# A change to a kernel

A Trainium2 kernel in raw Bass. Each change is traced through the code before it is run; then its result is given, and at the end why.

## The inputs

From the reference program:

~~~python
kernel_name = 'mk_macaron_d1_jaxref_r8_e97e4c'
~~~

The reference program's inputs, by name, type and shape:

~~~text
L0_attn_x: float32 [4, 256, 256]
L0_attn_Wq: float32 [256, 256]
L0_attn_Wk: float32 [256, 16]
L0_attn_Wv: float32 [256, 16]
L0_attn_Wo: float32 [256, 256]
L0_attn_bo: float32 [256]
L0_ffn_gate_weight: float32 [32, 256]
L0_ffn_gate_up_proj: float32 [32, 192, 256]
L0_ffn_down_proj: float32 [32, 256, 96]
L0_ffn_similarity: float32 [32, 32]
~~~

## The kernel

This version passes the check below. Parts that the changes do not touch are left out, as marked.

~~~python
import concourse.bass as bass
from concourse import mybir
from contextlib import ExitStack
P = 128
B, T, C = 4, 256, 256
NT = B * T // P
BT = T // P
KC = C // P
E, F = 32, 96
TOP, PRIM = 8, 4
SEC = TOP - PRIM
H, D = 16, 16
HB = P // D
EG = 4
G = E // EG
GC = EG * 2 * F
HC = GC // 2
FC = EG * F // P
RB = GC // P
STEPS = RB // 2 + FC
BIG = -1.0e30
EPS = 1e-5
HP = H // 2
HG = 4
VC = 3 * D + 1
SHIFT = 8.0
SMS = H // 4 + H // 2
MOVES = 3 * (H // HB)
PHASE = G * BT
ALL = 2 * B * PHASE
GU_BANKS = 3
JOBS_OF = {"GW": 1, "LNc": 1, "R1a": 1, "R1t": 1, "R2a": 1, "R2b0": 1, "R2b1": 1, "QK": 2, "SMT": 1,
           "OU1": 1, "OU2": 1, "PREP": 1} | {f"PS{w}": 2 for w in range(HP)} | {f"SM{m}": 1 for m in range(SMS)}
SPLIT = ("GW", "LNc", "QK", "PREP", "SMT")
PARTS = 4
LN = (("LNa", 0), ("LNb", 3), ("LNc", 6))
ROUTE = (("R1a", 9), ("R1t", 12), ("R1b", 15), ("R1c", 18), ("R2a", 21), ("R2b0", 24), ("R2b1", 25), ("R2c", 27), ("R2d", 30))
SM_AT, SM_EVERY, PS_AT = 22, 2, 57
ATTEND = ((("QK", 10),) + tuple((f"SM{m}", SM_AT + SM_EVERY * m) for m in range(SMS)) + (("SMT", SM_AT + SM_EVERY * SMS),)
          + tuple((f"PV{w}", PS_AT + PARTS * (w + 1)) for w in range(HP)) + tuple((f"PS{w}", PS_AT + PARTS * w) for w in range(HP))
          + tuple((f"OUn{i}", PS_AT + PARTS * 2 * (i + 1)) for i in range(H // HG))
          + (("OU1", PS_AT + PARTS * HP + 2), ("OU2", PS_AT + PARTS * HP + 5)))
AGAIN = PS_AT + PARTS * HP + 8
FIRST_ROUTER = {1: 4, 2: 36, 3: 92}
PREP_PARTS = (0, 1, 3)
def make_schedule():
    before = [("LNa", 0), ("GW", 0), ("LNb", 0), ("LNc", 0), ("R1a", 0), ("R1t", 0), ("R1b", 0), ("PREP", 0),
              ("R1c", 0), ("R2a", 0), ("R2b0", 0), ("R2b1", 0), ("PREP", 1), ("R2c", 0), ("PREP", 2), ("R2d", 0)]
    after = {0: [("PREP", 3), ("PREP", 4)], 1: [("PREP", 5)]}
    for b, start in FIRST_ROUTER.items():
        for name, off in LN + ROUTE:
            after.setdefault(start + off, []).append((name, b))
    for b in range(B):
        start = PARTS * (PHASE * (b + 1) + 2) - 1
        for name, off in LN:
            after.setdefault(start + off, []).append((name, B + b))
            after.setdefault(start + AGAIN + off, []).append((name, 2 * B + b))
        for name, off in ATTEND:
            after.setdefault(start + off, []).append((name, b))
        for name, off in ROUTE:
            after.setdefault(start + AGAIN + off, []).append((name, B + b))
    per_slot = len(PREP_PARTS)
    for m in range(STEPS * (G - 1)):
        after.setdefault(PARTS * (m // per_slot) + PREP_PARTS[m % per_slot], []).append(("PREP", STEPS + m))
    return before, after
BEFORE, AFTER = make_schedule()
TANH_SLOTS = {part // PARTS for part in AFTER for name, _ in AFTER[part] if name[0:2] == "PS"}
PLAIN = (max(AFTER) // PARTS // BT + 1) * BT
ORDER = BEFORE + [step for part in sorted(AFTER) for step in AFTER[part]]
def buffer_users(names):
    users = [step for step in ORDER if step[0] in names]
    return dict(zip(users[1:], users))
WORK_BEFORE = buffer_users(("LNb", "LNc", "QK", "R2b0", "R2b1", "R2d", "OU1", "OU2"))
for partner, name in (("LNb", "LNc"), ("OU1", "OU2")):
    assert all(before[0] == partner for step, before in WORK_BEFORE.items() if step[0] == name)
for chain in (("LNa", "LNb", "LNc"), ("R1a", "R1t", "R1b", "R1c", "R2a", "R2b0", "R2b1", "R2c", "R2d")):
    assert all(before[0] == chain[chain.index(step[0]) - 1] for step, before in buffer_users(chain).items())
def number_jobs():
    job, copy, seq, jobs, copies, seen = {}, {}, {}, 0, 0, {}
    for step in ORDER:
        for i in range(JOBS_OF.get(step[0], 0)):
            job[step, i] = jobs
            jobs += 1
        if step[0] in SPLIT:
            copy[step] = copies
            copies += 1
        seq[step] = seen.get(step[0], 0)
        seen[step[0]] = seq[step] + 1
    return job, copy, seq
JOB, COPY, SEQ = number_jobs()
def phase_of(u):
    return u // PHASE % B, u % PHASE // BT, u % BT
def macaron(nc, x_in, wq, wk, wv, wo, bo, gate_w, gate_up, down, sim, out):
    f32, f32r, u32 = mybir.dt.float32, mybir.dt.float32r, mybir.dt.uint32
    bf16, f16 = mybir.dt.bfloat16, mybir.dt.float16
    ALU, ACT, AX = mybir.AluOpType, mybir.ActivationFunctionType, mybir.AxisListType.X
# ... lines 97 to 100 left out
    q_dram = nc.dram_tensor("q_dram", (B, 2, P, H // HB, T), f32, kind="Internal").ap()
    with ExitStack() as ctx:
        def sb(name, shape, dt, stack=ctx):
            return stack.enter_context(nc.sbuf_tensor(name, shape, dt))
        def sem(name):
            return ctx.enter_context(nc.semaphore(name))
        x = sb("x", [P, NT, C], f32)
        xt_hi = sb("xt_hi", [P, KC, B * T], f32r)
        xt_lo = sb("xt_lo", [P, KC, B * T], f32r)
# ... lines 110 to 116 left out
        cw = sb("cw", [P, NT, E], f32)
        with ExitStack() as first_phase:
            raw_gu = sb("raw_gu", [P, RB, C], f32, first_phase)
            raw_d = sb("raw_d", [P, KC, EG, F], f32, first_phase)
        qs = sb("qs", [P, H, T], f32r)
        probs = sb("probs", [P, 3 * T], f32)
        p_hi, p_lo = sb("p_hi", [P, 3 * T], f16), sb("p_lo", [P, 3 * T], f16)
        work = sb("work", [P, 2, 2 * T], f32)
        xn = work[:, 0, :].rearrange("p (i c) -> p i c", i=BT)
        attn_t, prod = xn, work[:, 0, :]
        q_hi, q_lo = work[:, 0, :].bitcast(f32r), work[:, 1, :].bitcast(f32r)
        wq_hi, wq_lo = sb("wq_hi", [P, KC, C], f32r), sb("wq_lo", [P, KC, C], f32r)
        wk_hi, wk_lo = sb("wk_hi", [P, KC, 7 * D], f32r), sb("wk_lo", [P, KC, 7 * D], f32r)
        wv_hi, wv_lo = sb("wv_hi", [P, KC, D], f32r), sb("wv_lo", [P, KC, D], f32r)
        wo_sb = sb("wo_sb", [P, KC, C], f32)
        rows_ = sb("rows_", [33, C + P], f32)
        neg_hi = rows_[0:H, 0:T].bitcast(f32r)
        bo_row, ones_row = rows_[32:33, 0:C], rows_[32:33, C:C + P]
        ks = sb("ks", [P, T], f32r)
        v_raw = sb("v_raw", [P, BT, D], f32)
        v3 = sb("v3", [P, 2, BT, VC], bf16)
        neg_max = sb("neg_max", [P, BT, H], f32)
        attn = sb("attn", [P, BT, C], f32)
        neg_lo = attn[0:H, 0, 0:T].bitcast(f32r)
        rsum, summed = sb("rsum", [P, BT, HG], f32), sb("summed", [P, BT, HG, D], f32)
        ident = sb("ident", [P, P], f32)
        ident_b = sb("ident_b", [P, P], bf16)
        hide_q = sb("hide_q", [P, P], bf16)
        hide_k = sb("hide_k", [P, P], bf16)
        iota = sb("iota", [P, E], f32)
# ... lines 147 to 163 left out
        def bank(name):
            return ctx.enter_context(nc.psum_tensor(name, [P, 512], f32))
        gu_banks = [bank(f"gu{i}") for i in range(GU_BANKS)]
        tr_bank, dn_bank, pv_bank = bank("tr"), bank("dn"), bank("pv")
        job_banks = [bank("job0"), bank("job1")]
        gu_banks.append(job_banks[0])
        pv = pv_bank[:, 0:BT * HG * VC].rearrange("p (i h d) -> p i h d", i=BT, h=HG)
        x_loaded = [sem(f"x_loaded{b}") for b in range(B)]
        gate_loaded, sim_loaded = sem("gate_loaded"), sem("sim_loaded")
        raw_loaded, wo_loaded = sem("raw_loaded"), sem("wo_loaded")
        gu_loaded, d_loaded = sem("gu_loaded"), sem("d_loaded")
        q_out, q_moved, max_moved, out_stored = sem("q_out"), sem("q_moved"), sem("max_moved"), sem("out_stored")
        pool_chain, sim_cleared = sem("pool_chain"), sem("sim_cleared")
        ident_ready, consts_ready, attn_w_ready = sem("ident_ready"), sem("consts_ready"), sem("attn_w_ready")
        dve_chain = sem("dve_chain")
        job_filled = sem("job_filled")
        job_copied = sem("job_copied")
        job_drained = [sem("job_drained0"), sem("job_drained1")]
        var_ready, rstd_ready, xn_ready = sem("var_ready"), sem("rstd_ready"), sem("xn_ready")
        router_exp, onehot_ready, cw_ready = sem("router_exp"), sem("onehot_ready"), sem("cw_ready")
        p_hi_ready, p_ready, v_ready = sem("p_hi_ready"), sem("p_ready"), sem("v_ready")
        probs_used, pv_read = sem("probs_used"), sem("pv_read")
        gu_done, gate_done = sem("gu_done"), sem("gate_done")
        h_ready = sem("h_ready")
        tr_done, ht_hi_ready, ht_ready = sem("tr_done"), sem("ht_hi_ready"), sem("ht_ready")
        dn_done, x_added = sem("dn_done"), sem("x_added")
        block = ctx.enter_context(nc.Block())
        def base(b):
            return 64 * (b % 2)
        def filled(eng, step, i=0):
            eng.wait_ge(job_filled, JOB[step, i] + 1)
        def drained(eng, step, i=0):
            j = JOB[step, i]
            eng.wait_ge(job_drained[j % 2], j // 2 + 1)
        def job_bank(step, i=0):
            return job_banks[JOB[step, i] % 2][:, :]
        def drained_sem(step, i=0):
            return job_drained[JOB[step, i] % 2]
        def prep_parts(s, bank_):
            if s < RB // 2:
                return [(raw_gu[:, 2 * s + r, k * P:(k + 1) * P], bank_[:, (k * 2 + r) * P:(k * 2 + r + 1) * P])
                        for k in range(KC) for r in range(2)]
            j = s - RB // 2
            flat = raw_d[:, :, :, :].rearrange("p k e f -> p k (e f)")
            return [(flat[:, k, j * P:(j + 1) * P], bank_[:, k * P:(k + 1) * P]) for k in range(KC)]
        def prep_out(w_gu, w_d, s, bank_):
            g, s = s // STEPS, s % STEPS
            if s < RB // 2:
                return (w_gu[:, g, :, 2 * s * P:2 * (s + 1) * P],
                        bank_[:, 0:4 * P].rearrange("p (k n) -> p k n", k=KC))
            return w_d[:, g, s - RB // 2, :], bank_[:, 0:KC * P]
        def sm_chunk(m):
            return (0, 4 * m, 4, P) if m < H // 4 else (1, 2 * (m - H // 4), 2, T)
        def work_free(eng, me):
            prev = WORK_BEFORE.get(me)
            if prev is None:
                return
            name, n = prev
            if name in ("LNc", "OU2"):
                filled(eng, prev)
            elif name in ("R2b0", "R2b1"):
                drained(eng, prev)
            elif name == "R2d":
                eng.wait_ge(cw_ready, n + 1)
            elif name == "QK":
                eng.wait_ge(q_out, 32 * (n + 1))
        def walk(part, step, plain_group, last):
            def slot(u, loop):
                for q in range(PARTS):
                    part(q, u, *phase_of(u), loop)
                    for name, n in AFTER.get(PARTS * u + q, ()):
                        step(name, n)
# ... lines 236 to 250 left out
        def _(sp):
            for b in range(B):
                sp.dma_start(x[:, BT * b:BT * (b + 1), :], x_rows[:, BT * b:BT * (b + 1), :]).then_inc(x_loaded[b], 16)
                if b == 0:
                    sp.wait_ge(sim_cleared, 1)
                    for n in range(SEC):
                        sp.dma_start(sim_bd[n * E:(n + 1) * E, n * E:(n + 1) * E], sim).then_inc(sim_loaded, 16)
                    sp.dma_start(raw_gu[:], gate_up_rows[0]).then_inc(gu_loaded, 16)
                    for k in range(KC):
                        sp.dma_start(raw_d[:, k], down_rows[0, k]).then_inc(d_loaded, 16)
            sp.dma_start(bo_row, bo.rearrange("(a c) -> a c", a=1)).then_inc(wo_loaded, 16)
            sp.dma_start(wo_sb[:], wo.rearrange("(k p) n -> p k n", p=P)).then_inc(wo_loaded, 16)
            sp.dma_start(probs[:, 0:KC * C].rearrange("p (k n) -> p k n", k=KC),
                         wq.rearrange("(k p) n -> p k n", p=P)).then_inc(raw_loaded, 16)
            raw_kv = probs[:, KC * C:KC * (C + 2 * D)].rearrange("p (k n) -> p k n", k=KC)
            sp.dma_start(raw_kv[:, :, 0:D], wk.rearrange("(k p) n -> p k n", p=P)).then_inc(raw_loaded, 16)
            sp.dma_start(raw_kv[:, :, D:2 * D], wv.rearrange("(k p) n -> p k n", p=P)).then_inc(raw_loaded, 16)
            for g in range(1, G):
                filled(sp, ("PREP", (g - 1) * STEPS + RB // 2 - 1))
                sp.dma_start(raw_gu[:], gate_up_rows[g]).then_inc(gu_loaded, 16)
                filled(sp, ("PREP", g * STEPS - 1))
                for k in range(KC):
                    sp.dma_start(raw_d[:, k], down_rows[g, k]).then_inc(d_loaded, 16)
            for b in range(B):
                drained(sp, ("QK", b), 0)
                if b == 0:
                    filled(sp, ("PREP", G * STEPS - 1))
                if b >= 2:
                    sp.wait_ge(probs_used, HP * (b - 1))
                for m, part in enumerate((q_hi, q_lo)):
                    sp.dma_start(q_dram[b, m].rearrange("p a t -> p (a t)"), part.bitcast(f32)).then_inc(q_out, 16)
                sp.wait_ge(q_out, 32 * (b + 1))
                for row, m in ((0, 0), (D, 1), (2 * D, 0)):
                    for blk in range(H // HB):
                        sp.dma_start(qs[base(b) + row:base(b) + row + D, blk * HB:(blk + 1) * HB, :].bitcast(f32),
                                     q_dram[b, m, :, blk, :].rearrange("(h d) t -> d h t", d=D)).then_inc(q_moved, 16)
                drained(sp, ("SMT", b))
                for m, part in enumerate((neg_hi, neg_lo)):
                    row = base(b) + 3 * D + m
                    sp.dma_start(qs[row:row + 1, :, :].bitcast(f32), part.bitcast(f32)).then_inc(max_moved, 16)
            for t in range(NT):
                b, i = t // BT, t % BT
                sp.wait_ge(x_added, PHASE * (B + b + 1) - BT + i + 1)
                sp.dma_start(out_rows[:, t, :], x[:, t, :]).then_inc(out_stored, 16)
            sp.wait_ge(out_stored, 16 * NT)
        @block.gpsimd
        def _(pool):
            steps = [0]
            def link(ins):
                steps[0] += 1
                ins.then_inc(pool_chain, 1)
                pool.wait_ge(pool_chain, steps[0])
            def rsqrt(n):
                pool.wait_ge(var_ready, n + 1)
                nc.gpsimd.tensor_tensor(rstd[:], var_eps[:], minus_half[:], ALU.pow).then_inc(rstd_ready, 1)
            nc.gpsimd.memset(sim_bd[:], 0.0).then_inc(sim_cleared, 1)
            link(nc.gpsimd.memset(ident[:], 0.0))
            link(nc.gpsimd.memset(minus_half[:], -0.5))
            link(nc.gpsimd.affine_select(out=ident[:], in_=ident[:], compare_op=ALU.not_equal, fill=1.0,
                                         base=0, pattern=[[-1, P]], channel_multiplier=1))
            nc.gpsimd.tensor_copy(ident_b[:], ident[:]).then_inc(ident_ready, 1)
            link(nc.gpsimd.iota(iota[:], pattern=[[1, E]], base=0, channel_multiplier=0,
                                allow_small_or_imprecise_dtypes=True))
# ... lines 314 to 316 left out
            rsqrt(0)
            pool.wait_ge(sim_loaded, 16 * SEC)
            nc.gpsimd.affine_select(out=sim_bd[:], in_=sim_bd[:], compare_op=ALU.not_equal, fill=1.0,
                                    base=0, pattern=[[-1, P]], channel_multiplier=1).then_inc(consts_ready, 1)
            link(nc.gpsimd.memset(hide_q[:], 0.0))
            link(nc.gpsimd.affine_select(out=hide_q[:], in_=hide_q[:], compare_op=ALU.is_ge, fill=BIG,
                                         base=0, pattern=[[1, P]], channel_multiplier=-1))
            link(nc.gpsimd.memset(hide_k[:], 0.0))
            link(nc.gpsimd.affine_select(out=hide_k[:], in_=hide_k[:], compare_op=ALU.is_ge, fill=BIG,
                                         base=0, pattern=[[-1, P]], channel_multiplier=1))
            link(nc.gpsimd.memset(v3[:, :, :, 3 * D:VC], 1.0))
            link(nc.gpsimd.memset(ks[32:64, :].bitcast(f32), 1.0))
            link(nc.gpsimd.memset(ks[96:128, :].bitcast(f32), 1.0))
            pool.wait_ge(raw_loaded, 16 * 3)
            link(nc.gpsimd.memset(wk_hi[:].bitcast(f32), 0.0))
            link(nc.gpsimd.memset(wk_lo[:].bitcast(f32), 0.0))
            raw = probs[:, 0:KC * C].rearrange("p (k n) -> p k n", k=KC)
            raw_kv = probs[:, KC * C:KC * (C + 2 * D)].rearrange("p (k n) -> p k n", k=KC)
            link(nc.gpsimd.tensor_copy(wq_hi[:], raw))
            link(nc.gpsimd.tensor_tensor(wq_lo[:], raw, wq_hi[:].bitcast(f32), ALU.subtract))
            link(nc.gpsimd.tensor_copy(wv_hi[:], raw_kv[:, :, D:2 * D]))
            link(nc.gpsimd.tensor_tensor(wv_lo[:], raw_kv[:, :, D:2 * D], wv_hi[:].bitcast(f32), ALU.subtract))
            for n in (0, 1, 2, 4, 5, 6):
                cols = slice(n * D, (n + 1) * D)
                link(nc.gpsimd.tensor_copy(wk_hi[:, :, cols], raw_kv[:, :, 0:D]))
                last = nc.gpsimd.tensor_tensor(wk_lo[:, :, cols], raw_kv[:, :, 0:D],
                                               wk_hi[:, :, cols].bitcast(f32), ALU.subtract)
                if n == 6:
                    last.then_inc(attn_w_ready, 1)
                else:
                    link(last)
            def split_v(n):
                drained(pool, ("QK", n), 1)
                if n >= 2:
                    pool.wait_ge(probs_used, HP * (n - 1))
                a, b, c = (v3[:, n % 2, :, m * D:(m + 1) * D] for m in range(3))
                link(nc.gpsimd.tensor_copy(a, v_raw[:]))
                link(nc.gpsimd.tensor_tensor(v_raw[:], v_raw[:], a, ALU.subtract))
                link(nc.gpsimd.tensor_copy(b, v_raw[:]))
                nc.gpsimd.tensor_tensor(c, v_raw[:], b, ALU.subtract).then_inc(v_ready, 1)
            def rest_of_probs(m):
                pool.wait_ge(p_hi_ready, m + 1)
                if m >= 1:
                    pool.wait_ge(probs_used, m)
                nc.gpsimd.tensor_tensor(p_lo[:], probs[:], p_hi[:], ALU.subtract).then_inc(p_ready, 1)
            for name, n in ORDER[1:]:
                if name == "LNa":
                    rsqrt(SEQ[name, n])
                elif name[0:2] == "PS":
                    rest_of_probs(HP * n + int(name[2:]))
                elif name == "QK":
                    split_v(n)
        @block.scalar
        def _(act):
            def copy(out_, in_, scale=1.0):
                return nc.scalar.activation(out_, in_, ACT.Copy, scale=scale)
            act.dma_start(attn[0:E, 0, :], gate_w).then_inc(gate_loaded, 16)
            def step(name, n):
                me = (name, n)
                if name == "PREP":
                    filled(act, me)
                    o, i = prep_out(wgu_hi, wd_hi, n, job_bank(me))
                    copy(o, i).then_inc(job_copied, 1)
                elif name == "GW":
                    filled(act, me)
                    copy(gw_hi[:].rearrange("p k e -> p (k e)"), job_bank(me)[:, 0:KC * E]).then_inc(job_copied, 1)
                elif name == "LNc":
                    filled(act, me)
                    cols = slice(T * (n % B), T * (n % B + 1))
                    copy(xt_hi[:, :, cols], job_bank(me).rearrange("p (k n) -> p k n", k=KC)).then_inc(job_copied, 1)
                elif name == "R1a":
                    filled(act, me)
                    if n >= 1:
                        filled(act, ("R2b1", n - 1))
                    copy(logits_t, job_bank(me)[0:E, 0:T]).then_inc(drained_sem(me), 1)
                elif name == "R1t":
                    drained(act, me)
                    nc.scalar.activation(pr[:], pr[:], ACT.Exp).then_inc(router_exp, 1)
                elif name == "R2a":
                    filled(act, me)
                    copy(onehot_t[:], job_bank(me)[:, 0:P].bitcast(bf16).rearrange("p (i n) -> p i n", i=BT))\
                        .then_inc(drained_sem(me), 1)
                elif name == "QK":
                    filled(act, me, 0)
                    work_free(act, me)
                    copy(q_hi, job_bank(me, 0), scale=D ** -0.5).then_inc(job_copied, 1)
                elif name == "SMT":
                    filled(act, me)
                    if n >= 1:
                        act.wait_ge(max_moved, 32 * n)
                    nc.scalar.activation(neg_hi, job_bank(me)[0:H, 0:T], ACT.Copy, bias=SHIFT).then_inc(job_copied, 1)
                elif name[0:2] == "PS":
                    w = int(name[2:])
                    if n == 0 and w == 0:
                        act.wait_ge(attn_w_ready, 1)
                    for half, (lo, hi) in enumerate(((0, 2 * T), (2 * T, 3 * T))):
                        filled(act, me, half)
                        if half == 0 and HP * n + w >= 1:
                            act.wait_ge(p_ready, HP * n + w)
                        nc.scalar.activation(probs[:, lo:hi], job_bank(me, half)[:, 0:hi - lo], ACT.Exp)\
                            .then_inc(drained_sem(me, half), 1)
                    for half in range(2):
                        drained(act, me, half)
                    if HP * n + w >= 1:
                        act.wait_ge(probs_used, HP * n + w)
                    copy(p_hi[:], probs[:]).then_inc(p_hi_ready, 1)
                elif name == "OU1":
                    filled(act, me)
                    work_free(act, me)
                    copy(attn_t, job_bank(me).rearrange("p (i n) -> p i n", i=BT)).then_inc(drained_sem(me), 1)
            def gate(a, u, i, loop):
                act.wait_ge(gu_done, u * 2 + a + 1)
                if a == 0 and not (isinstance(u, int) and u < 2):
                    act.wait_ge(tr_done, u - 1)
                src = gu_banks[(2 * i + a) if loop else (2 * u + a) % GU_BANKS]
                gate_cols = src[:, 0:HC].rearrange("p (e n) -> p e n", e=2)[:, :, 0:F]
                if isinstance(u, int) and u in TANH_SLOTS:
                    nc.scalar.activation(h[:, i, 2 * a:2 * a + 2, :], gate_cols, ACT.Tanh, scale=0.5).then_inc(gate_done, 1)
                else:
                    nc.scalar.activation(h[:, i, 2 * a:2 * a + 2, :], gate_cols, ACT.Silu).then_inc(gate_done, 1)
            def keep_hi(u, i):
                act.wait_ge(tr_done, u + 1)
                if not (isinstance(u, int) and u < 2):
                    act.wait_ge(dn_done, u - 1)
                copy(ht_hi[:, i, :], tr_bank[:, 0:FC * P]).then_inc(ht_hi_ready, 1)
            def part(q, u, b, g, i, loop):
                if q < 2:
                    gate(q, u, i, loop)
                elif q == 2 and not (isinstance(u, int) and u < 1):
                    keep_hi(u - 1, 1 - i)
            def plain_group(u0, b, g0):
                with act.Fori(g0, G) as g:
                    for i in range(BT):
                        for q in range(PARTS):
                            part(q, g * BT + (u0 + i), b, g, i, True)
            walk(part, step, plain_group, lambda: keep_hi(ALL - 1, 1))
        @block.vector
        def _(dve):
            steps = [0]
            V = nc.vector
            def link(ins):
                steps[0] += 1
                ins.then_inc(dve_chain, 1)
                dve.wait_ge(dve_chain, steps[0])
            four = [P, BT, SEC, PRIM]
            def choose(n, b, oh, w8):
                link(V.tensor_reduce(best[:], cand[:], AX, ALU.max))
                link(V.tensor_tensor(pick[:], cand[:], best[:, :, :, None].to_broadcast(four), ALU.is_equal))
                link(V.tensor_tensor(pick[:], pick[:], rank[:, None, None, :].to_broadcast(four), ALU.mult))
                V.tensor_scalar(best[:], best[:], 0.5, None, ALU.is_ge)
                link(V.tensor_reduce(gain[:], pick[:], AX, ALU.max))
                V.tensor_tensor(moved[:], best[:], w8[:, :, PRIM:TOP], ALU.mult)
                link(V.tensor_tensor(pick[:], pick[:], gain[:, :, :, None].to_broadcast(four), ALU.is_equal))
                V.tensor_tensor(slot_w[:, :, PRIM:TOP], w8[:, :, PRIM:TOP], moved[:], ALU.subtract)
                link(V.tensor_tensor(pick[:], pick[:], moved[:, :, :, None].to_broadcast(four), ALU.mult))
                link(V.tensor_reduce(gain[:], pick[:].rearrange("p i j k -> p i k j"), AX, ALU.add))
                link(V.tensor_tensor(slot_w[:, :, 0:PRIM], w8[:, :, 0:PRIM], gain[:], ALU.add))
            def compare(me, i, oh):
                prod4 = prod.rearrange("p (j k e) -> p j k e", j=SEC, k=PRIM)
                rows = job_bank(me)[:, 0:P].rearrange("p (j e) -> p j e", j=SEC)
                V.tensor_tensor(prod4, rows[:, :, None, :].to_broadcast([P, SEC, PRIM, E]),
                                oh[:, i, None, 0:PRIM, :].to_broadcast([P, SEC, PRIM, E]), ALU.mult)\
                    .then_inc(drained_sem(me), 1)
                drained(dve, me)
                link(V.tensor_reduce(cand[:, i], prod4, AX, ALU.add))
            def step(name, n):
                me = (name, n)
                b, oh, w8 = n % B, onehot[:], top[:]
                if name == "PREP":
                    dve.wait_ge(job_copied, COPY[me] + 1)
                    o, i = prep_out(wgu_lo, wd_lo, n, job_bank(me))
                    o_hi, _ = prep_out(wgu_hi, wd_hi, n, job_bank(me))
                    V.tensor_tensor(o, i, o_hi.bitcast(f32), ALU.subtract).then_inc(drained_sem(me), 1)
                elif name == "GW":
                    dve.wait_ge(job_copied, COPY[me] + 1)
                    V.tensor_tensor(gw_lo[:].rearrange("p k e -> p (k e)"), job_bank(me)[:, 0:KC * E],
                                    gw_hi[:].rearrange("p k e -> p (k e)").bitcast(f32), ALU.subtract)\
                        .then_inc(drained_sem(me), 1)
                elif name == "LNa":
                    if n < B:
# ... lines 497 to 515 left out
                elif name == "LNc":
                    dve.wait_ge(job_copied, COPY[me] + 1)
                    cols = slice(T * b, T * (b + 1))
                    V.tensor_tensor(xt_lo[:, :, cols], job_bank(me).rearrange("p (k n) -> p k n", k=KC),
                                    xt_hi[:, :, cols].bitcast(f32), ALU.subtract).then_inc(drained_sem(me), 1)
                    drained(dve, me)
                elif name == "R1t":
# ... lines 523 to 525 left out
                    V.tensor_tensor(pr[:], logits, pmax[:, :, None].to_broadcast([P, BT, E]), ALU.subtract)\
                        .then_inc(drained_sem(me), 1)
                elif name == "R1b":
                    dve.wait_ge(router_exp, n + 1)
# ... lines 530 to 559 left out
                    prod8 = prod.rearrange("p (i k e) -> p i k e", i=BT, k=TOP)
                    link(V.tensor_tensor(prod8, oh, slot_w[:, :, :, None].to_broadcast([P, BT, TOP, E]), ALU.mult))
                    V.tensor_reduce(cw[:, BT * b:BT * (b + 1), :], prod8.rearrange("p i k e -> p i e k"), AX, ALU.add)\
                        .then_inc(cw_ready, 1)
                    dve.wait_ge(cw_ready, n + 1)
                elif name == "QK":
                    dve.wait_ge(job_copied, COPY[me] + 1)
                    V.scalar_tensor_tensor(q_lo, job_bank(me, 0), D ** -0.5, q_hi.bitcast(f32),
                                           ALU.mult, ALU.subtract).then_inc(drained_sem(me, 0), 1)
                    filled(dve, me, 1)
                    if n == 0:
                        dve.wait_ge(attn_w_ready, 1)
                    if n >= 1:
                        dve.wait_ge(v_ready, n)
                    if n >= 2:
                        dve.wait_ge(probs_used, HP * (n - 1))
                    kv = job_bank(me, 1)
                    o = base(n)
                    link(V.tensor_copy(ks[o:o + 3 * D, :], kv[o:o + 3 * D, 0:T]))
                    low = slice(o + 2 * D, o + 3 * D)
                    V.tensor_tensor(ks[low, :], kv[low, 0:T], ks[low, :].bitcast(f32), ALU.subtract)
                    V.tensor_copy(v_raw[:], kv[:, T:T + BT * D].rearrange("p (i d) -> p i d", i=BT))\
                        .then_inc(drained_sem(me, 1), 1)
                elif name == "SMT":
                    dve.wait_ge(job_copied, COPY[me] + 1)
                    if n >= 1:
                        filled(dve, ("OU1", n - 1))
                    V.scalar_tensor_tensor(neg_lo, job_bank(me)[0:H, 0:T], SHIFT, neg_hi.bitcast(f32),
                                           ALU.add, ALU.subtract).then_inc(drained_sem(me), 1)
                elif name[0:2] == "SM":
                    i, hh, heads, _ = sm_chunk(int(name[2:]))
                    filled(dve, me)
                    V.tensor_reduce(neg_max[:, i, hh:hh + heads], job_bank(me).rearrange("p (a n) -> p a n", a=heads),
                                    AX, ALU.max, negate=True).then_inc(drained_sem(me), 1)
                elif name[0:3] == "OUn":
                    g = int(name[3])
# ... lines 596 to 604 left out
                elif name == "OU2":
                    filled(dve, me)
                    tiles = slice(BT * n, BT * (n + 1))
                    V.tensor_tensor(x[:, tiles, :], job_bank(me).rearrange("p (i c) -> p i c", i=BT), x[:, tiles, :],
                                    ALU.add).then_inc(drained_sem(me), 1)
            def weigh(a, u, b, g, i, loop):
                if isinstance(u, int) and u % PHASE == 0 and a == 0:
# ... lines 612 to 623 left out
            def keep_lo(u, i):
                dve.wait_ge(ht_hi_ready, u + 1)
                if not (isinstance(u, int) and u < 2):
                    dve.wait_ge(dn_done, u - 1)
                V.tensor_tensor(ht_lo[:, i, :], tr_bank[:, 0:FC * P], ht_hi[:, i, :].bitcast(f32),
                                ALU.subtract).then_inc(ht_ready, 1)
            def add(u, t):
                half = 0.25 if isinstance(u, int) and u in TANH_SLOTS else 0.5
                dve.wait_ge(dn_done, u + 1)
                if not (isinstance(u, int) and u < 2):
                    dve.wait_ge(x_added, u - 1)
                V.scalar_tensor_tensor(x[:, t, :], dn_bank[:, 0:C], half, x[:, t, :], ALU.mult, ALU.add).then_inc(x_added, 1)
            def part(q, u, b, g, i, loop):
                if q < 2:
                    weigh(q, u, b, g, i, loop)
                elif q == 2 and not (isinstance(u, int) and u < 1):
                    keep_lo(u - 1, 1 - i)
                elif q == 3 and not (isinstance(u, int) and u < 2):
                    b2 = phase_of(u - 2)[0] if isinstance(u, int) else b
                    add(u - 2, BT * b2 + i)
            def plain_group(u0, b, g0):
                with dve.Fori(g0, G) as g:
                    for i in range(BT):
                        for q in range(PARTS):
                            part(q, g * BT + (u0 + i), b, g, i, True)
            def last():
                keep_lo(ALL - 1, 1)
                add(ALL - 2, NT - 2)
                add(ALL - 1, NT - 1)
            walk(part, step, plain_group, last)
        @block.tensor
        def _(pe):
            def mm(out_, lhs, rhs, start, stop, **kw):
                return nc.tensor.matmul(out_, lhs, rhs, start=start, stop=stop, **kw)
            def claim(step, i=0):
                j = JOB[step, i]
                if j >= 2:
                    pe.wait_ge(job_drained[j % 2], j // 2)
                return job_banks[j % 2][:, :]
            def split_product(out_, parts):
                for m, (lhs, rhs) in enumerate(parts):
                    ins = mm(out_, lhs, rhs, m == 0, m == len(parts) - 1)
                return ins
            def three(a_hi, a_lo, b_hi, b_lo):
                return [(a_lo, b_hi), (a_hi, b_lo), (a_hi, b_hi)]
            def step(name, n):
# ... lines 670 to 673 left out
                if name == "PREP":
                    if n % STEPS == 0:
                        pe.wait_ge(gu_loaded, 16 * (n // STEPS + 1))
                    if n % STEPS == RB // 2:
                        pe.wait_ge(d_loaded, 16 * KC * (n // STEPS + 1))
                    dst = claim(me)
                    for raw, place in prep_parts(n % STEPS, dst):
                        ins = nc.tensor.transpose(place, raw, ident[:])
                    ins.then_inc(job_filled, 1)
                elif name == "GW":
                    pe.wait_ge(ident_ready, 1)
                    pe.wait_ge(gate_loaded, 16)
                    dst = claim(me)
                    for k in range(KC):
                        ins = nc.tensor.transpose(dst[:, k * E:(k + 1) * E], attn[0:E, 0, k * P:(k + 1) * P], ident[0:E, 0:E])
                    ins.then_inc(job_filled, 1)
                elif name == "LNc":
                    dst = claim(me)
                    pe.wait_ge(xn_ready, SEQ[me] + 1)
                    for k in range(KC):
                        for i in range(BT):
                            ins = nc.tensor.transpose(dst[:, (k * BT + i) * P:(k * BT + i + 1) * P],
                                                      xn[:, i, k * P:(k + 1) * P], ident[:])
                    ins.then_inc(job_filled, 1)
                elif name == "R1a":
                    dst = claim(me)
# ... lines 700 to 703 left out
                    for m, (a, w) in enumerate(((xt_hi, gw_lo), (xt_hi, gw_hi), (xt_lo, gw_lo), (xt_lo, gw_hi))):
                        if m == 2:
                            drained(pe, ln)
                        for k in range(KC):
                            ins = mm(dst[0:E, 0:T], w[:, k, :], a[:, k, cols], m == k == 0, m == 3 and k == KC - 1)
                    ins.then_inc(job_filled, 1)
                elif name == "R1t":
                    dst = claim(me)
                    drained(pe, ("R1a", n))
                    for i in range(BT):
                        ins = nc.tensor.transpose(dst[:, i * E:(i + 1) * E], logits_t[:, i * P:(i + 1) * P], ident[0:E, 0:E])
                    ins.then_inc(job_filled, 1)
                elif name == "R2a":
                    flipped = claim(me)[:, 0:P].bitcast(bf16)
# ... lines 718 to 720 left out
                    for i in range(BT):
                        ins = nc.tensor.transpose(flipped[:, i * P:(i + 1) * P],
                                                  onehot[:, i, PRIM:TOP, :].rearrange("p k e -> p (k e)"), ident_b[:])
                    ins.then_inc(job_filled, 1)
                elif name[0:3] == "R2b":
                    dst = claim(me)
                    drained(pe, ("R2a", n))
                    mm(dst[:, 0:P], onehot_t[:, int(name[3]), :], sim_bd[:], True, True).then_inc(job_filled, 1)
                elif name == "QK":
                    dst = claim(me, 0)
                    drained(pe, ("LNc", B + n))
                    if n == 0:
                        pe.wait_ge(attn_w_ready, 1)
                    for blk in range(H // HB):
                        w = slice(blk * P, (blk + 1) * P)
                        ins = split_product(dst[:, blk * T:(blk + 1) * T],
                                            [p_ for k in range(KC) for p_ in
                                             three(wq_hi[:, k, w], wq_lo[:, k, w], xt_hi[:, k, cols], xt_lo[:, k, cols])])
                    ins.then_inc(job_filled, 1)
                    dst = claim(me, 1)
                    split_product(dst[0:7 * D, 0:T], [p_ for k in range(KC) for p_ in
                                                      three(wk_hi[:, k, :], wk_lo[:, k, :], xt_hi[:, k, cols], xt_lo[:, k, cols])])
                    for i in range(BT):
                        ins = split_product(dst[:, T + i * D:T + (i + 1) * D],
                                            [p_ for k in range(KC) for p_ in
                                             three(xt_hi[:, k, tok[i]], xt_lo[:, k, tok[i]], wv_hi[:, k, :], wv_lo[:, k, :])])
                    ins.then_inc(job_filled, 1)
                elif name == "SMT":
                    dst = claim(me)
                    for m in (SMS - 2, SMS - 1):
                        drained(pe, (f"SM{m}", n))
                    for i in range(BT):
                        ins = nc.tensor.transpose(dst[0:H, i * P:(i + 1) * P], neg_max[:, i, :], ident[:])
                    ins.then_inc(job_filled, 1)
                elif name[0:2] == "SM":
                    if name == "SM0":
                        pe.wait_ge(q_moved, 16 * MOVES * (n + 1))
                        drained(pe, ("QK", n), 1)
                    rows = slice(base(n), base(n) + 3 * D)
                    i, hh, heads, width = sm_chunk(int(name[2:]))
                    dst = claim(me)
                    mm(dst.rearrange("p (a n) -> p a n", a=heads)[:, :, width - P:width], hide_q[:],
                       ident_b[:, None, :].to_broadcast([P, heads, P]), True, False, skip_group_check=True)
                    for a in range(heads):
                        ins = mm(dst[:, a * width:(a + 1) * width], qs[rows, hh + a, i * P:(i + 1) * P],
                                 ks[rows, 0:width], False, a == heads - 1, skip_group_check=True)
                    ins.then_inc(job_filled, 1)
                elif name[0:2] == "PS":
                    scores(n, int(name[2:]))
                elif name[0:2] == "PV":
                    times_v(n, int(name[2:]))
                elif name == "OU1":
                    dst = claim(me)
                    pe.wait_ge(pv_read, H // HG * (n + 1))
                    for i in range(BT):
                        for k in range(KC):
                            ins = nc.tensor.transpose(dst[:, (i * KC + k) * P:(i * KC + k + 1) * P],
                                                      attn[:, i, k * P:(k + 1) * P], ident[:])
                    ins.then_inc(job_filled, 1)
                elif name == "OU2":
                    dst = claim(me)
# ... lines 782 to 784 left out
                    for i in range(BT):
                        cols = slice(i * C, (i + 1) * C)
                        mm(dst[:, cols], ones_row, bo_row, True, False)
                        for k in range(KC):
                            ins = mm(dst[:, cols], attn_t[:, i, k * P:(k + 1) * P], wo_sb[:, k, :], False, k == KC - 1)
                    ins.then_inc(job_filled, 1)
            def scores(n, w):
                me = (f"PS{w}", n)
# ... lines 793 to 798 left out
                mm(dst[:, :, 0:P], hide_k[:], diagonal, True, False, skip_group_check=True)
                mm(dst, ks[rows, 0:P], qs[rows, heads, :], False, True, skip_group_check=True).then_inc(job_filled, 1)
                dst = claim(me, 1)[:, 0:2 * P].rearrange("p (a n) -> p a n", a=2)
                mm(dst, hide_k[:], diagonal, True, False, skip_group_check=True)
                mm(dst, ks[rows, P:T], qs[rows, heads, P:T], False, True, skip_group_check=True).then_inc(job_filled, 1)
            def times_v(n, w):
                pe.wait_ge(p_ready, HP * n + w + 1)
                if w == 0:
                    pe.wait_ge(v_ready, n + 1)
                if 2 * w % HG == 0 and HP * n + w > 0:
                    pe.wait_ge(pv_read, (HP * n + w) * 2 // HG)
# ... lines 810 to 838 left out
            def transpose_h(u, i):
                pe.wait_ge(h_ready, u * 2 + 2)
                if not (isinstance(u, int) and u < 1):
                    pe.wait_ge(ht_ready, u)
                flat = h[:, i].rearrange("p e f -> p (e f)")
                for j in range(FC):
                    ins = nc.tensor.transpose(tr_bank[:, j * P:(j + 1) * P], flat[:, j * P:(j + 1) * P], ident[:])
                ins.then_inc(tr_done, 1)
            def down_products(u, g, i):
                if isinstance(u, int) and u < PHASE and i == 0:
                    for s in range(RB // 2, STEPS):
                        drained(pe, ("PREP", STEPS * g + s))
                pe.wait_ge(ht_ready, u + 1)
                if not (isinstance(u, int) and u < 1):
                    pe.wait_ge(x_added, u)
                ins = split_product(dn_bank[:, 0:C], [p_ for j in range(FC) for p_ in
                                                      three(ht_hi[:, i, j * P:(j + 1) * P], ht_lo[:, i, j * P:(j + 1) * P],
                                                            wd_hi[:, g, j, :], wd_lo[:, g, j, :])])
                ins.then_inc(dn_done, 1)
            def part(q, u, b, g, i, loop):
                if q < 2:
                    gate_up_products(q, u, b, g, i, loop)
                elif q == 2 and not (isinstance(u, int) and u < 1):
                    transpose_h(u - 1, 1 - i)
                elif q == 3 and not (isinstance(u, int) and u < 2):
                    down_products(u - 2, phase_of(u - 2)[1] if isinstance(u, int) else g - 1, i)
            def plain_group(u0, b, g0):
                if u0 + g0 * BT == PLAIN:
                    pe.wait_ge(h_ready, 2 * PLAIN)
                with pe.Fori(g0, G) as g:
                    for i in range(BT):
                        for q in range(PARTS):
                            part(q, g * BT + (u0 + i), b, g, i, True)
            def last():
                transpose_h(ALL - 1, 1)
                down_products(ALL - 2, G - 1, 0)
                down_products(ALL - 1, G - 1, 1)
            walk(part, step, plain_group, last)
_INS = ["L0_attn_x", "L0_attn_Wq", "L0_attn_Wk", "L0_attn_Wv", "L0_attn_Wo", "L0_attn_bo",
        "L0_ffn_gate_weight", "L0_ffn_gate_up_proj", "L0_ffn_down_proj", "L0_ffn_similarity"]
def kernel(**inputs):
# ... lines 880 to 885 left out
    for name in _INS:
        a = _np.ascontiguousarray(inputs[name])
        arrays[f"in_{name}"] = a
        args.append(nc.dram_tensor(f"in_{name}", a.shape, _mybir.dt.from_np(a.dtype), kind="ExternalInput").ap())
    args.append(nc.dram_tensor("out_x", (B, T, C), _mybir.dt.float32, kind="ExternalOutput").ap())
# ... lines 891 to 894 left out
~~~

## The check

Each version is built for the chip and then run in the instruction-level simulator with its race detector on. The run must end, and the outputs must be finite and agree with the reference within bounds. A version can fail by a data race, a semaphore race, a deadlock, NaN or inf, wrong values, a read of memory that it has not written, or a refusal by the build. The simulator fills memory that was never written with NaN and refuses most reads of bytes that still belong to an earlier tile.

## Change 1, to the kernel above

~~~diff
--- before.py
+++ after.py
@@ -29,24 +29,26 @@
 PHASE = G * BT
 ALL = 2 * B * PHASE
 GU_BANKS = 3
-JOBS_OF = {"GW": 1, "LNc": 1, "R1a": 1, "R1t": 1, "R2a": 1, "R2b0": 1, "R2b1": 1, "QK": 2, "SMT": 1,
+JOBS_OF = {"GW": 1, "LNc": 1, "R1a": 1, "R1t": 1, "R2a": 1, "R2b0": 1, "R2b1": 1, "QK": 2, "VT": 1, "SMT": 1,
            "OU1": 1, "OU2": 1, "PREP": 1} | {f"PS{w}": 2 for w in range(HP)} | {f"SM{m}": 1 for m in range(SMS)}
 SPLIT = ("GW", "LNc", "QK", "PREP", "SMT")
 PARTS = 4
 LN = (("LNa", 0), ("LNb", 3), ("LNc", 6))
 ROUTE = (("R1a", 9), ("R1t", 12), ("R1b", 15), ("R1c", 18), ("R2a", 21), ("R2b0", 24), ("R2b1", 25), ("R2c", 27), ("R2d", 30))
 SM_AT, SM_EVERY, PS_AT = 22, 2, 57
-ATTEND = ((("QK", 10),) + tuple((f"SM{m}", SM_AT + SM_EVERY * m) for m in range(SMS)) + (("SMT", SM_AT + SM_EVERY * SMS),)
+ATTEND = ((("QK", 10), ("VT", 10 + 2)) + tuple((f"SM{m}", SM_AT + SM_EVERY * m) for m in range(SMS)) + (("SMT", SM_AT + SM_EVERY * SMS),)
           + tuple((f"PV{w}", PS_AT + PARTS * (w + 1)) for w in range(HP)) + tuple((f"PS{w}", PS_AT + PARTS * w) for w in range(HP))
           + tuple((f"OUn{i}", PS_AT + PARTS * 2 * (i + 1)) for i in range(H // HG))
           + (("OU1", PS_AT + PARTS * HP + 2), ("OU2", PS_AT + PARTS * HP + 5)))
 AGAIN = PS_AT + PARTS * HP + 8
 FIRST_ROUTER = {1: 4, 2: 36, 3: 92}
+PREPS_BEFORE = 3
+FIRST_PREPS = (0, 0, 1, 2, 3, 4, 5, 6, 7)
 PREP_PARTS = (0, 1, 3)
 def make_schedule():
     before = [("LNa", 0), ("GW", 0), ("LNb", 0), ("LNc", 0), ("R1a", 0), ("R1t", 0), ("R1b", 0), ("PREP", 0),
               ("R1c", 0), ("R2a", 0), ("R2b0", 0), ("R2b1", 0), ("PREP", 1), ("R2c", 0), ("PREP", 2), ("R2d", 0)]
-    after = {0: [("PREP", 3), ("PREP", 4)], 1: [("PREP", 5)]}
+    after = {}
     for b, start in FIRST_ROUTER.items():
         for name, off in LN + ROUTE:
             after.setdefault(start + off, []).append((name, b))
@@ -59,8 +61,10 @@
             after.setdefault(start + off, []).append((name, b))
         for name, off in ROUTE:
             after.setdefault(start + AGAIN + off, []).append((name, B + b))
+    for s, part in zip(range(PREPS_BEFORE, 2 * STEPS), FIRST_PREPS):
+        after.setdefault(part, []).append(("PREP", s))
     per_slot = len(PREP_PARTS)
-    for m in range(STEPS * (G - 1)):
+    for m in range(STEPS, STEPS * (G - 1)):
         after.setdefault(PARTS * (m // per_slot) + PREP_PARTS[m % per_slot], []).append(("PREP", STEPS + m))
     return before, after
 BEFORE, AFTER = make_schedule()
@@ -126,11 +130,11 @@
         attn_t, prod = xn, work[:, 0, :]
         q_hi, q_lo = work[:, 0, :].bitcast(f32r), work[:, 1, :].bitcast(f32r)
         wq_hi, wq_lo = sb("wq_hi", [P, KC, C], f32r), sb("wq_lo", [P, KC, C], f32r)
-        wk_hi, wk_lo = sb("wk_hi", [P, KC, 7 * D], f32r), sb("wk_lo", [P, KC, 7 * D], f32r)
-        wv_hi, wv_lo = sb("wv_hi", [P, KC, D], f32r), sb("wv_lo", [P, KC, D], f32r)
+        wkv_hi, wkv_lo = sb("wkv_hi", [P, KC, P], f32r), sb("wkv_lo", [P, KC, P], f32r)
         wo_sb = sb("wo_sb", [P, KC, C], f32)
-        rows_ = sb("rows_", [33, C + P], f32)
+        rows_ = sb("rows_", [P, C + P], f32)
         neg_hi = rows_[0:H, 0:T].bitcast(f32r)
+        v_t = rows_[P - 2 * D:P, 0:T]
         bo_row, ones_row = rows_[32:33, 0:C], rows_[32:33, C:C + P]
         ks = sb("ks", [P, T], f32r)
         v_raw = sb("v_raw", [P, BT, D], f32)
@@ -181,7 +185,8 @@
         job_drained = [sem("job_drained0"), sem("job_drained1")]
         var_ready, rstd_ready, xn_ready = sem("var_ready"), sem("rstd_ready"), sem("xn_ready")
         router_exp, onehot_ready, cw_ready = sem("router_exp"), sem("onehot_ready"), sem("cw_ready")
-        p_hi_ready, p_ready, v_ready = sem("p_hi_ready"), sem("p_ready"), sem("v_ready")
+        p_hi_ready, p_ready = sem("p_hi_ready"), sem("p_ready")
+        v_t_ready, v_ready = sem("v_t_ready"), sem("v_ready")
         probs_used, pv_read = sem("probs_used"), sem("pv_read")
         gu_done, gate_done = sem("gu_done"), sem("gate_done")
         h_ready = sem("h_ready")
@@ -328,25 +333,23 @@
             link(nc.gpsimd.memset(ks[32:64, :].bitcast(f32), 1.0))
             link(nc.gpsimd.memset(ks[96:128, :].bitcast(f32), 1.0))
             pool.wait_ge(raw_loaded, 16 * 3)
-            link(nc.gpsimd.memset(wk_hi[:].bitcast(f32), 0.0))
-            link(nc.gpsimd.memset(wk_lo[:].bitcast(f32), 0.0))
+            link(nc.gpsimd.memset(wkv_hi[:].bitcast(f32), 0.0))
+            link(nc.gpsimd.memset(wkv_lo[:].bitcast(f32), 0.0))
             raw = probs[:, 0:KC * C].rearrange("p (k n) -> p k n", k=KC)
             raw_kv = probs[:, KC * C:KC * (C + 2 * D)].rearrange("p (k n) -> p k n", k=KC)
             link(nc.gpsimd.tensor_copy(wq_hi[:], raw))
             link(nc.gpsimd.tensor_tensor(wq_lo[:], raw, wq_hi[:].bitcast(f32), ALU.subtract))
-            link(nc.gpsimd.tensor_copy(wv_hi[:], raw_kv[:, :, D:2 * D]))
-            link(nc.gpsimd.tensor_tensor(wv_lo[:], raw_kv[:, :, D:2 * D], wv_hi[:].bitcast(f32), ALU.subtract))
-            for n in (0, 1, 2, 4, 5, 6):
+            for n in (0, 1, 2, 4, 5, 6, 7):
                 cols = slice(n * D, (n + 1) * D)
-                link(nc.gpsimd.tensor_copy(wk_hi[:, :, cols], raw_kv[:, :, 0:D]))
-                last = nc.gpsimd.tensor_tensor(wk_lo[:, :, cols], raw_kv[:, :, 0:D],
-                                               wk_hi[:, :, cols].bitcast(f32), ALU.subtract)
-                if n == 6:
+                raw = raw_kv[:, :, D:2 * D] if n == 7 else raw_kv[:, :, 0:D]
+                link(nc.gpsimd.tensor_copy(wkv_hi[:, :, cols], raw))
+                last = nc.gpsimd.tensor_tensor(wkv_lo[:, :, cols], raw, wkv_hi[:, :, cols].bitcast(f32), ALU.subtract)
+                if n == 7:
                     last.then_inc(attn_w_ready, 1)
                 else:
                     link(last)
             def split_v(n):
-                drained(pool, ("QK", n), 1)
+                drained(pool, ("VT", n))
                 if n >= 2:
                     pool.wait_ge(probs_used, HP * (n - 1))
                 a, b, c = (v3[:, n % 2, :, m * D:(m + 1) * D] for m in range(3))
@@ -364,7 +367,7 @@
                     rsqrt(SEQ[name, n])
                 elif name[0:2] == "PS":
                     rest_of_probs(HP * n + int(name[2:]))
-                elif name == "QK":
+                elif name == "VT":
                     split_v(n)
         @block.scalar
         def _(act):
@@ -400,6 +403,10 @@
                     filled(act, me, 0)
                     work_free(act, me)
                     copy(q_hi, job_bank(me, 0), scale=D ** -0.5).then_inc(job_copied, 1)
+                    filled(act, me, 1)
+                    if n >= 1:
+                        filled(act, ("VT", n - 1))
+                    copy(v_t, job_bank(me, 1)[P - 2 * D:P, 0:T]).then_inc(v_t_ready, 1)
                 elif name == "SMT":
                     filled(act, me)
                     if n >= 1:
@@ -569,17 +576,20 @@
                     filled(dve, me, 1)
                     if n == 0:
                         dve.wait_ge(attn_w_ready, 1)
-                    if n >= 1:
-                        dve.wait_ge(v_ready, n)
                     if n >= 2:
                         dve.wait_ge(probs_used, HP * (n - 1))
                     kv = job_bank(me, 1)
                     o = base(n)
                     link(V.tensor_copy(ks[o:o + 3 * D, :], kv[o:o + 3 * D, 0:T]))
                     low = slice(o + 2 * D, o + 3 * D)
-                    V.tensor_tensor(ks[low, :], kv[low, 0:T], ks[low, :].bitcast(f32), ALU.subtract)
-                    V.tensor_copy(v_raw[:], kv[:, T:T + BT * D].rearrange("p (i d) -> p i d", i=BT))\
+                    V.tensor_tensor(ks[low, :], kv[low, 0:T], ks[low, :].bitcast(f32), ALU.subtract)\
                         .then_inc(drained_sem(me, 1), 1)
+                elif name == "VT":
+                    filled(dve, me)
+                    if n >= 1:
+                        dve.wait_ge(v_ready, n)
+                    V.tensor_copy(v_raw[:], job_bank(me)[:, 0:BT * 2 * D].rearrange("p (i d) -> p i d", i=BT)[:, :, D:2 * D])\
+                        .then_inc(drained_sem(me), 1)
                 elif name == "SMT":
                     dve.wait_ge(job_copied, COPY[me] + 1)
                     if n >= 1:
@@ -738,12 +748,15 @@
                                              three(wq_hi[:, k, w], wq_lo[:, k, w], xt_hi[:, k, cols], xt_lo[:, k, cols])])
                     ins.then_inc(job_filled, 1)
                     dst = claim(me, 1)
-                    split_product(dst[0:7 * D, 0:T], [p_ for k in range(KC) for p_ in
-                                                      three(wk_hi[:, k, :], wk_lo[:, k, :], xt_hi[:, k, cols], xt_lo[:, k, cols])])
-                    for i in range(BT):
-                        ins = split_product(dst[:, T + i * D:T + (i + 1) * D],
-                                            [p_ for k in range(KC) for p_ in
-                                             three(xt_hi[:, k, tok[i]], xt_lo[:, k, tok[i]], wv_hi[:, k, :], wv_lo[:, k, :])])
+                    ins = split_product(dst[:, 0:T], [p_ for k in range(KC) for p_ in
+                                                      three(wkv_hi[:, k, :], wkv_lo[:, k, :], xt_hi[:, k, cols], xt_lo[:, k, cols])])
+                    ins.then_inc(job_filled, 1)
+                elif name == "VT":
+                    dst = claim(me)
+                    pe.wait_ge(v_t_ready, n + 1)
+                    for i in range(BT):
+                        ins = nc.tensor.transpose(dst[:, i * 2 * D:(i + 1) * 2 * D], v_t[:, i * P:(i + 1) * P],
+                                                  ident[P - 2 * D:P, P - 2 * D:P])
                     ins.then_inc(job_filled, 1)
                 elif name == "SMT":
                     dst = claim(me)
~~~

### Trace

1. The diff, hunk by hunk:
   - `JOBS_OF` gains `"VT": 1`, and `ATTEND` places it at `10 + 2`, two parts after `QK`.
   - `FIRST_PREPS` spreads PREP 3..11 over parts 0..7. The later loop starts at `m = STEPS`.
   - `wk_*` and `wv_*` become `wkv_*` `[P, KC, P]`. `rows_` grows to 128 partitions, with `v_t` at rows 96..127.
   - A semaphore `v_t_ready` is added.
   - Pool: the weight loop covers blocks 0,1,2,4,5,6,7, and `split_v` waits on VT.
   - ACT: QK also copies `v_t` from the second QK bank.
   - DVE: `v_raw` is written in VT, and the `v_ready` wait moves there.
   - PE: one 128-column product, then VT transposes.

2. Constants: GC = 768, RB = 6, FC = 3, STEPS = 6, G = 8, PHASE = 16, HP = 8, SMS = 12, and AGAIN = 57+32+8 = 97.

3. PREP count. Three come before the loop. The zip pairs `range(3, 12)` with nine parts, giving PREP 3..11 at 0,0,1,2,3,4,5,6,7. Then m = 6..41 gives PREP 12..47 from part 8 to part 55. The total is 48, as before, with none repeated.

4. Can an earlier PREP now wait on something later?
   - PREP 6 (part 2) needs `gu_loaded` 32; its load waits `filled(sp, ("PREP", 2))`, which is in `BEFORE`.
   - PREP 9 (part 5) needs `d_loaded` for g = 1, which waits for PREP 5 at part 1.
   - PREP 12 (part 8) needs the g = 2 load, which waits for PREP 8 at part 4.
   - For g = 1 the gate-up slot is u = 2, part 8, by which time PREP 6..8 are issued. Its down product is at part 19, after PREP 9..11.

   `gate_up_products` is left out, but every producer stands earlier in `ORDER`, so no cycle arises.

5. Where does VT fall in the job order? `start` = 71, 135, 199, 263, so QK is at 81, 145, 209, 273 and VT at 83, 147, 211, 275. PREPs end at 55, and the routers cover 4..34, 36..66 and 92..122. The previous batch's steps sit at its offsets 74..76 there. PS and PV fall on 73 and 77, OUn on 73 and 81, and the second LN begins at 97, so none lies in 74..76. Hence QK takes jobs j and j+1 and VT takes j+2. VT uses the bank of QK's first job, and `claim` waits for that job's `q_lo` drain.

6. `drained_sem(me, 1)` is now incremented by DVE alone, while ACT also reads that bank. Can PE overwrite it under ACT? The bank's next job is j+3, claimed after VT in PE program order. VT executes `pe.wait_ge(v_t_ready, n + 1)`, and that increment sits on the ACT copy itself. The overwrite is therefore ordered after ACT's read. This holds only because no job falls between QK and VT, as step 5 found.

7. Read against read in that bank. ACT reads rows 96..127 after `filled(act, me, 1)`. DVE reads `kv[o:o + 3 * D, 0:T]` after `filled(dve, me, 1)`.
   - For n = 0 and 2, o = 0: rows 0..47, quadrants 0 and 1, disjoint from ACT's quadrant 3.
   - For n = 1 and 3, o = 64: rows 64..111, so rows 96..111 share quadrant 3 with ACT, and no semaphore orders the two.

   The Trainium skill's PSUM page counts ACT against DVE reads of one bank and quadrant in the same cycle as a collision. Nothing closes this on silicon. As a memory race it is two reads with no write, so no value depends on their order. Timing separates them somewhat. DVE must first finish `q_lo` over 512 columns, which itself starts after ACT's `q_hi`, while ACT goes straight from `q_hi` to the `v_t` copy. If the second fill arrives late, both start together. This remains the open point.

8. `v_t` reuse: ACT waits `filled(act, ("VT", n - 1))`, so PE has read the old value. The other users of `rows_` are rows 0..15 (`neg_hi`) and row 32 (`bo_row`, `ones_row`), disjoint from 96..127.

9. Operand legality for the transpose. The input `v_t[:, i*P:(i+1)*P]` is [32, 128] at partition 96. The identity slice `ident[96:128, 96:128]` is a true 32x32 identity at the same start. The output is [128, 32]. The tensor engine page gives 0/32/64/96 as row-tile positions. ACT copies partitions 96..127 to the same partitions, f32 to f32.

10. Values. Block 7 of `wkv` holds V, so PSUM rows 112..127 are V transposed, and rows 96..111 are K block 6. After the transpose, columns 16..31 of each 32 are V, which `[:, :, D:2 * D]` selects. Block 3 stays zero from the memset, so all 128 PSUM rows are written. `ks` still receives only three blocks, so its ones rows survive. The three-term split of the products is the same.

11. Waits moved on DVE. `v_ready` protected `v_raw`, and now precedes the `v_raw` write in VT. The `ks` wait on `probs_used` stays. The QK drain now sits on the `ks` low subtraction, which comes after the linked `ks` copy, so SM0's wait covers all of `ks`.

12. Pool. `split_v` waits `drained(pool, ("VT", n))`, incremented by the `v_raw` copy itself. For n = 2 it needs `probs_used` 8, from batch 0's PV7 at part 160, well before 211. The last `wkv` operation increments `attn_w_ready` with all others linked. Rebinding `raw` comes after its last use for wq.

13. Semaphore order and deadlock. `job_drained` increments stay serialized because `claim` holds back job j+2 until job j has drained. ACT's QK step needs only QK fills, LNc and the previous VT, all earlier on PE, so PE's VT wait is met.

14. Space: wk and wv used 896 + 128 bytes per partition in each of hi and lo; wkv uses 1024 in each. `rows_` keeps the same row length.

15. Weighing. Values, buffer reuse, job parity and schedule all close. The riskiest new access is ACT's read of the second QK bank. Its reuse is closed by `pe.wait_ge(v_t_ready, n + 1)`. Its overlap with DVE's read at n = 1 and 3 is a pair of reads, harmful only if a bank conflict between reads is reported. A pass is the likelier forecast, with a bank conflict as the main alternative.

Verdict before the run: it passes the check (chance of passing: 62 in 100).

### Result

The version failed with a data race.

~~~text
PsumBankConflict: PSUM bank conflict (core 0): Activation READ(job0) and the earlier DVE READ(job0) both use PSUM bank 6, partitions 96-127, and nothing orders them: the earlier instruction is DVE instruction #481 and engine Activation is only synchronized with DVE instructions through #468.
Prior Instruction I-2753 : DVE TensorCopy wait:S[job_filled]>=103 out=[dt.float32r@ks_set+16384:[[256, 48], [1, 256]]] in=[dt.float32@job0_set+32768:[[512, 48], [1, 256]]]  update:S[dve_chain]++1
Current Instruction I-893 : ACT Activation wait:S[job_filled]>=71 out=[dt.float32@rows__set+36864:[[384, 32], [1, 256]]] in=[dt.float32@job0_set+49152:[[512, 32], [1, 256]], 0, 1, 0] func=ActivationFunctionType.Copy  update:S[v_t_ready]++1
~~~

## Trying a fix

Step 7 found this. The DVE copy waiting for 103 is batch 1's `ks` copy from partition 64; ACT's read at 49152 starts at partition 96. A repair can order both; making DVE wait for `v_t_ready` also makes the bank's drain count cover ACT's read.

~~~diff
--- before.py
+++ after.py
@@ -579,4 +579,5 @@
                     if n >= 2:
                         dve.wait_ge(probs_used, HP * (n - 1))
+                    dve.wait_ge(v_t_ready, n + 1)
                     kv = job_bank(me, 1)
                     o = base(n)
~~~

Both DVE reads of the second QK bank now follow the ACT copy, so partitions 96-127 are never read together. ACT reaches that copy after `q_hi`, the second fill and the earlier VT fill, none of which needs this DVE step, so no cycle appears. All increments of `v_t_ready` come from ACT in order. The four added jobs keep the final bank parity. A fault hidden in left-out lines remains the main risk; a pass is likely. Chance of passing: 88 in 100.

The patched version passed the check.

The run confirms that this bank conflict is gone; the patched version was not run on a chip. The wait is a true order and cures the fault. It gives up the overlap between ACT's `v_t` copy and DVE's `ks` work, also for even n, where the quadrants are disjoint. ACT could instead wait `drained(act, me, 1)` before its copy; step 6's order would still hold PE back. That variant was not run.

## Why change 1 failed

The deciding rule comes from the message and the Trainium skill's PSUM page, which agree: two engines may not access one bank and quadrant together, reads included. By the page, an overlap on a chip raises `PSUM_COLLISION` and colliding readers mostly get wrong data; whether the two overlap there was not run. Before the change ACT did not read the second QK bank, so DVE was its only reader.

The trace in hindsight. Step 7 found the exact pair, then argued it down. It wrote "two reads with no write, so no value depends on their order" and let that weigh towards a pass, though it kept the pair as "the open point". The quoted inference does not carry over to PSUM: the page cited in the same step says that colliding reads return wrong data. The check's list does not name a PSUM bank conflict, but the result reports it as a data race.

The step also leaned on "Timing separates them somewhat", although no printed wait orders the two reads. Step 15 repeated the error with "harmful only if a bank conflict between reads is reported".

Step 5 holds, and so does step 6's conclusion: VT directly follows the two QK jobs, and PE's wait on `v_t_ready` keeps the bank from being overwritten under ACT. Only the word "only" in step 6 is too strong: with one job between QK and VT, VT itself would be the next user of that bank, and PE waits on `v_t_ready` before its transposes write. That order binds PE, not DVE. The patched version supplies the missing one with a DVE wait on the same semaphore.

To carry over. When a change gives a second engine a read of a PSUM bank that another engine already reads, check each base offset for a shared 32-partition quadrant. Where one is shared, demand that waits order the two reads, directly or through another engine, just as for a write.
